# High/low split of x made by a direct fp32r copy, with an in-kernel check of the copy's low bits, and the Pool, Vector and PE ordering around it

A Trainium2 kernel in raw Bass, reviewed for correctness before it was run.

## The reference

~~~python
import numpy as np
import jax
import jax.numpy as jnp
def _softmax(x, axis=-1):
    return jax.nn.softmax(x, axis=axis)
def _gelu(x):
    return jax.nn.gelu(x, approximate=True)
def _silu(x):
    return jax.nn.silu(x)
def _sigmoid(x):
    return jax.nn.sigmoid(x)
def _layernorm(x, axis=-1, eps=1e-05):
    m = jnp.mean(x, axis=axis, keepdims=True)
    v = jnp.var(x, axis=axis, keepdims=True)
    return (x - m) / jnp.sqrt(v + eps)
def _scatter_add(tgt, idx, src, axis=0):
    return tgt.at[idx].add(src)
def _segment_sum(src, seg, n):
    return jax.ops.segment_sum(src, seg, n)
kernel_name = 'mk_adj_resnorm_d1_adj_r2_f619af'
def setup_inputs(seed: int=0):
    np.random.seed(seed)
    _w = jnp.asarray
    def _rec_inputs():
        import jax
        import jax.numpy as jnp
        _gk = jax.random.key(seed)
        x = -0.0002928 + 1 * jax.random.normal(jax.random.fold_in(_gk, 1), (8, 1024, 128), jnp.float32)
        _w = (1.0 + jnp.arange(1024, dtype=jnp.float32)) ** (-0.5)
        _w = _w / _w.mean()
        _pij = jnp.clip(0.015625 * _w[:, None] * _w[None, :], 0.0, 1.0)
        _a = jax.random.uniform(jax.random.fold_in(_gk, 2), (8, 1024, 1024)) < _pij
        adj = _a.astype(jnp.int32)
        return (x, adj)
    x, adj = _rec_inputs()
    def _L0_gnn_setup():
        import jax, jax.numpy as jnp
        import numpy as np
        B, N, D_IN, D_OUT, R = (8, 1024, 128, 128, 4)
        key = jax.random.key(seed)
        k1, k2, k3, k4 = jax.random.split(key, 4)
        x = jax.random.normal(k1, (B, N, D_IN), dtype=jnp.float32)
        adj = jnp.zeros((1,), dtype=jnp.float32)
        relation = jax.random.randint(k2, (B, N, N), 0, R + 1, dtype=jnp.int32)
        weight = jax.random.normal(k3, (R, D_IN, D_OUT), dtype=jnp.float32) * 0.05
        bias = jax.random.normal(k4, (D_OUT,), dtype=jnp.float32) * 0.05
        return {'x': x, 'adj': adj, 'relation': relation, 'weight': weight, 'bias': bias}
    _L0_gnn_all = _L0_gnn_setup()
    _L0_gnn_in = {k: v for k, v in _L0_gnn_all.items() if k in ('adj', 'weight', 'bias')}
    del _L0_gnn_all
    return {'x': x, 'adj': adj, 'L0_gnn_adj': _L0_gnn_in['adj'], 'L0_gnn_weight': _L0_gnn_in['weight'], 'L0_gnn_bias': _L0_gnn_in['bias']}
def reference(x, adj, L0_gnn_adj, L0_gnn_weight, L0_gnn_bias):
    import jax
    import jax.numpy as jnp
    def _L0_gnn_ref(x, adj, relation, weight, bias):
        import jax, jax.numpy as jnp
        import numpy as np
        B, N, D_IN, D_OUT, R = (8, 1024, 128, 128, 4)
        rel_ids = jnp.arange(1, weight.shape[0] + 1, dtype=relation.dtype)
        masks = (relation[None] == rel_ids[:, None, None, None]).astype(x.dtype)
        h = jnp.einsum('rbnm,bmd->rbnd', masks, x)
        y = jnp.einsum('rbnd,rdo->bno', h, weight)
        return y + bias
    x = _layernorm(x + _L0_gnn_ref(x, L0_gnn_adj, adj, L0_gnn_weight, L0_gnn_bias), axis=-1)
    return x
_drawn_inputs = setup_inputs
def setup_inputs(seed=0):
    import zlib
    import numpy as np
    out = dict(_drawn_inputs(seed))
    spreads = {}
    factors = {}
    for name, (base, spread) in spreads.items():
        noise = np.random.default_rng([zlib.crc32(name.encode()), seed]).standard_normal(out[name].shape)
        drawn = base * np.exp(spread * noise) if base else spread * noise
        out[name] = jnp.asarray(drawn.astype(out[name].dtype))
    for name, factor in factors.items():
        out[name] = (out[name] * factor).astype(out[name].dtype)
    return out
~~~

## The kernel before

This version passed the check below.

~~~python
import concourse.bass as bass
from concourse import mybir
from contextlib import ExitStack
WORD = 4
CH = 4
SET = 60.0
CAP = 2.0
FULL = 2048.5
TOP_BITS = 0xFFFFF000
def relational_layer(nc, x, adj, weight, bias, out):
    fp32, fp32r, bf16 = mybir.dt.float32, mybir.dt.float32r, mybir.dt.bfloat16
    code = mybir.dt.float8e5
    i32, u32, u8 = mybir.dt.int32, mybir.dt.uint32, mybir.dt.uint8
    ALU, ACT, AX = mybir.AluOpType, mybir.ActivationFunctionType, mybir.AxisListType
    B, N, D = x.shape
    R = weight.shape[0]
    P = 128
    TILES = N // P
    J = N // (WORD * P)
    O = TILES // CH
    OP = O * P
    HT = 2 * O
    UNITS = CH * B
    HALVES = 2 * B
    NADJ = 8
    NX = 4
    NMASK = 4
    NMT = 4
    NTOTAL = 3
    NBANK = 3
    NTP = 3
    NY = 2
    BANK = 512
    EPS = 1e-5
    LAST = B - 1
    PARTS = (0, 32, 64)
    x_p = x.rearrange("b (p t) d -> b p (t d)", p=P)
    out_p = out.rearrange("b (p t) d -> b p (t d)", p=P)
    adj_p = adj.rearrange("b (p c o) m -> b c p (o m)", p=P, c=CH)
    ctx = ExitStack()
    with ctx:
        def sb(name, shape, dt):
            return ctx.enter_context(nc.sbuf_tensor(name, shape, dt))
        def pb(name, shape, dt):
            return ctx.enter_context(nc.psum_tensor(name, shape, dt))
        def sem(name):
            return ctx.enter_context(nc.semaphore(name))
        adj_sb = sb("adj_sb", [P, NADJ, O * N], i32)
        mask = sb("mask", [P, NMASK, O * N], u8)
        maskT = sb("maskT", [P, NMT, J, WORD, OP], fp32r)
        counts = sb("counts", [P, UNITS], fp32)
        x_sb = sb("x_sb", [P, NX, TILES, D], fp32)
        x_top = sb("x_top", [P, TILES, D], u32)
        x_hi = sb("x_hi", [P, 2, TILES, D], fp32r)
        x_lo = sb("x_lo", [P, 2, TILES, D], fp32r)
        h_sb = sb("h_sb", [P, 2, HT, P], fp32)
        w_sb = sb("w_sb", [P, R, D], fp32)
        bias_rows = sb("bias_rows", [P, D], fp32)
        bias_rest = sb("bias_rest", [P, D], fp32)
        bias_fine = sb("bias_fine", [P, D], fp32)
        bias_parts = sb("bias_parts", [P, D], bf16)
        spread = sb("spread", [P, P], bf16)
        identity = sb("identity", [P, P], fp32)
        ones = sb("ones", [P, P], fp32)
        power = sb("power", [P, TILES], fp32)
        eps = sb("eps", [P, TILES], fp32)
        total = sb("total", [P, NTOTAL, TILES, D], fp32)
        stats = sb("stats", [P, 2, TILES, 6], fp32)
        mean_var = sb("mean_var", [P, 2, TILES, 2], fp32)
        var_eps = sb("var_eps", [P, 2, TILES], fp32)
        minus_mean = sb("minus_mean", [P, 2, TILES], fp32)
        scale = sb("scale", [P, 2, TILES], fp32)
        shift = sb("shift", [P, 2, TILES], fp32)
        out_sb = sb("out_sb", [P, B, TILES, D], fp32)
        above = sb("above", [P, 2], fp32)
        warm = sb("warm", [P, BANK], bf16)
        scratch = sb("scratch", [P, R * CH + 2], fp32)
        act_scratch = sb("act_scratch", [P, R * CH + 1], fp32)
        flag = sb("flag", [1, 1], i32)
        h_all = adj_sb[:, CH:CH + 2].rearrange("d n w -> d (n w)").bitcast(fp32).rearrange(
            "d (r t p) -> d r t p", r=R, t=TILES)
        h_ps = pb("h_ps", [P, NBANK, BANK], fp32)
        y_ps = pb("y_ps", [P, NY, HT, D], fp32)
        tp_ps = pb("tp_ps", [P, NTP, BANK], fp32)
        weights_loaded = sem("weights_loaded")
        bias_cleared = sem("bias_cleared")
        bias_loaded = sem("bias_loaded")
        bias_split = sem("bias_split")
        const_set = sem("const_set")
        warm_set = sem("warm_set")
        scratch_set = sem("scratch_set")
        x_loaded = [sem(f"x_loaded{s}") for s in range(NX)]
        adj_loaded = [sem(f"adj_loaded{s}") for s in range(NADJ)]
        masked = sem("masked")
        turned = sem("turned")
        expanded = sem("expanded")
        topped = sem("topped")
        hi_made = sem("hi_made")
        lo_made = sem("lo_made")
        multiplied = sem("multiplied")
        h_copied = sem("h_copied")
        projected = sem("projected")
        added = sem("added")
        measured = sem("measured")
        aggregated = sem("aggregated")
        var_ready = sem("var_ready")
        negated = sem("negated")
        scaled = sem("scaled")
        shifted = sem("shifted")
        normed = sem("normed")
        act_normed = sem("act_normed")
        stored = sem("stored")
        flag_step = sem("flag_step")
        flag_counted = sem("flag_counted")
        flag_ready = sem("flag_ready")
        g_loaded = sem("g_loaded")
        g_topped = sem("g_topped")
        g_split = sem("g_split")
        g_masked = sem("g_masked")
        g_turned = sem("g_turned")
        g_expanded = sem("g_expanded")
        g_multiplied = sem("g_multiplied")
        g_h_copied = sem("g_h_copied")
        g_projected = sem("g_projected")
        g_added = sem("g_added")
        g_measured = sem("g_measured")
        g_aggregated = sem("g_aggregated")
        g_var_ready = sem("g_var_ready")
        g_scaled = sem("g_scaled")
        g_normed = sem("g_normed")
        g_stored = sem("g_stored")
        ALL = slice(0, TILES)
        HALF = [slice(0, HT), slice(HT, TILES)]
        QUARTER = [slice(c * O, (c + 1) * O) for c in range(CH)]
        def flat(tiles):
            return tiles.rearrange("p t d -> p (t d)")
        def upper(values):
            return values.bitcast(bf16).rearrange("p (d two) -> p two d", two=2)[:, 1, :]
        def load_adj(eng, b, ch, slot, done):
            eng.dma_start(adj_sb[:, slot], adj_p[b, ch]).then_inc(done, 16)
        def load_x(eng, b, slot, done):
            eng.dma_start(flat(x_sb[:, slot]), x_p[b]).then_inc(done, 16)
        def store(eng, b, place, tiles, done):
            eng.dma_start(out_p[b][:, tiles.start * D:tiles.stop * D], flat(out_sb[:, place, tiles])).then_inc(done, 16)
        def take_top(x_slot, done):
            nc.vector.tensor_scalar(flat(x_top[:, :]), flat(x_sb[:, x_slot]).bitcast(u32), TOP_BITS, None,
                                    ALU.bitwise_and).then_inc(done, 1)
        def take_lo(eng, x_slot, slot, done):
            eng.tensor_tensor(flat(x_lo[:, slot]), flat(x_sb[:, x_slot]), flat(x_top[:, :]).bitcast(fp32),
                              ALU.subtract).then_inc(done, 1)
        def turn_words(of, bank, done):
            words = of.bitcast(fp32).rearrange("p (o k j) -> p o j k", o=O, j=J)
            for j in range(J):
                for o in range(O):
                    place = (j * O + o) * P
                    last = nc.tensor.transpose(tp_ps[:, bank, place:place + P], words[:, o, j], identity[:, :])
            last.then_inc(done, 1)
        def turned_codes(bank):
            return tp_ps[:, bank].bitcast(code).rearrange("k (j q e) -> k j e q", j=J, e=WORD)
        def part_products(part, slot, places, bank, first, last_part):
            n = (places.stop - places.start) * OP
            for t in range(TILES):
                last = nc.tensor.matmul(h_ps[:, bank, 0:n], (x_hi, x_lo)[part][:, slot, t, :],
                                        maskT[:, places, t // WORD, t % WORD, :],
                                        start=(first and t == 0), stop=(last_part and t == TILES - 1))
            return last
        def spread_bias(y, tiles):
            n = tiles.stop - tiles.start
            nc.tensor.matmul(y[:, 0:n, :], spread[:, :], bias_parts[:, :].unsqueeze(1).to_broadcast([P, n, D]),
                             start=True, stop=False)
        def project(h_of, y, relations, tiles, done, by):
            for n, s in enumerate(range(tiles.start, tiles.stop)):
                for r in range(relations):
                    last = nc.tensor.matmul(y[:, n, :], h_of(r)[:, s], w_sb[:, r, :], start=False,
                                            stop=(r == relations - 1 and s == tiles.stop - 1))
            last.then_inc(done, by)
        def measure_rows(slot, place, tiles, done, by):
            for s in range(tiles.start, tiles.stop):
                last = nc.vector.bn_stats(stats[:, slot, s, :], total[:, place, s, :])
            last.then_inc(done, by)
        def aggregate_rows(slot, tiles, done, by):
            for s in range(tiles.start, tiles.stop):
                last = nc.vector.bn_aggr(mean_var[:, slot, s, :], stats[:, slot, s, :])
            last.then_inc(done, by)
        def lift_variance(slot, tiles, done, by):
            n = tiles.stop - tiles.start
            nc.vector.tensor_tensor(var_eps[:, slot, tiles], mean_var[:, slot, tiles, 1], eps[:, 0:n], ALU.add).then_inc(done, by)
        def row_scales(slot, tiles, done, by):
            nc.gpsimd.tensor_tensor(scale[:, slot, tiles], var_eps[:, slot, tiles], power[:, tiles], ALU.pow).then_inc(done, by)
        def normalize(b, slot, place, tiles, done, by):
            for s in tiles:
                last = nc.vector.scalar_tensor_tensor(out_sb[:, b, s, :], total[:, place, s, :], mean_var[:, slot, s, 0:1],
                                                      scale[:, slot, s:s + 1].to_broadcast([P, D]), ALU.subtract, ALU.mult)
            last.then_inc(done, by)
        block = ctx.enter_context(nc.Block())
        @block.sync
        def _(sp):
            def load_unit(u):
                if u >= NADJ:
                    sp.wait_ge(masked, u - NADJ + 1)
                load_adj(sp, u // CH, u % CH, u % NADJ, adj_loaded[u % NADJ])
            def load_batch(b):
                if b >= NX:
                    sp.wait_ge(added, CH * (b - NX + 1))
                load_x(sp, b, b % NX, x_loaded[b % NX])
            load_unit(0)
            load_batch(0)
            for u in range(1, UNITS):
                load_unit(u)
                if u % CH == (2 if u >= CH else 3) and u // CH + 1 < B:
                    load_batch(u // CH + 1)
            for b in range(LAST):
                sp.wait_ge(normed, CH * (b + 1))
                sp.wait_ge(act_normed, CH * (b + 1))
                store(sp, b, b, ALL, stored)
            sp.wait_ge(normed, CH * LAST + 2)
            sp.wait_ge(act_normed, CH * LAST + 2)
            store(sp, LAST, LAST, HALF[0], stored)
            for c in range(2):
                sp.wait_ge(normed, CH * LAST + 3 + c)
                sp.wait_ge(act_normed, CH * LAST + 3)
                store(sp, LAST, LAST, QUARTER[2 + c], stored)
            sp.wait_ge(flag_ready, 1)
            again = sp.value_load(flag[0:1, 0:1], min_val=0, max_val=P)
            sp.wait_ge(stored, 16 * (LAST + 3))
            with sp.If(again > 0):
                sp.dma_start(w_sb[:, 1:R, :], weight[1:R].rearrange("r d o -> d r o")).then_inc(weights_loaded, 16)
                sp.sem_inc(g_stored, 16)
                with sp.Fori(0, B) as b:
                    sp.wait_ge(g_stored, 16 * (b + 1))
                    load_x(sp, b, 0, g_loaded)
                    for ch in range(CH):
                        load_adj(sp, b, ch, ch, g_loaded)
                    sp.wait_ge(g_normed, b + 1)
                    store(sp, b, 0, ALL, g_stored)
                sp.wait_ge(g_stored, 16 * (B + 1))
            sp.end_ifs()
        @block.gpsimd
        def _(pool):
            nc.gpsimd.memset(warm[:, :], 0.0).then_inc(warm_set, 1)
            nc.gpsimd.memset(bias_rows[:, :], 0.0).then_inc(bias_cleared, 1)
            nc.gpsimd.memset(ones[:, :], 1.0).then_inc(const_set, 1)
            pool.wait_ge(const_set, 1)
            nc.gpsimd.affine_select(identity[:, :], ones[:, :], [[-1, P]], ALU.is_equal, 0.0, base=0,
                                    channel_multiplier=1).then_inc(const_set, 1)
            nc.gpsimd.memset(power[:, :], -0.5).then_inc(const_set, 1)
            nc.gpsimd.memset(eps[:, :], EPS).then_inc(const_set, 1)
            nc.gpsimd.memset(spread[:, :], 1.0).then_inc(const_set, 1)
            nc.gpsimd.memset(bias_parts[:, :], 0.0).then_inc(bias_split, 1)
            def split_bias():
                pool.wait_ge(bias_loaded, 16 * len(PARTS))
                nc.gpsimd.tensor_tensor(bias_rest[:, :], bias_rows[:, :], upper(bias_rows[:, :]),
                                        ALU.subtract).then_inc(bias_split, 1)
                pool.wait_ge(bias_split, 2)
                nc.gpsimd.tensor_tensor(bias_fine[:, :], bias_rest[:, :], upper(bias_rest[:, :]),
                                        ALU.subtract).then_inc(bias_split, 1)
            def hi(b):
                pool.wait_ge(topped, b + 1)
                if b >= 2:
                    pool.wait_ge(multiplied, CH * (b - 1))
                nc.gpsimd.tensor_copy(flat(x_hi[:, b % 2]), flat(x_top[:, :]).bitcast(fp32)).then_inc(hi_made, 1)
            def lo(b):
                take_lo(nc.gpsimd, b % NX, b % 2, lo_made)
            def scales(b, tiles, count, by):
                pool.wait_ge(var_ready, count)
                if b >= 2:
                    pool.wait_ge(normed, CH * (b - 1))
                    pool.wait_ge(act_normed, CH * (b - 1))
                nc.gpsimd.tensor_scalar(minus_mean[:, b % 2, tiles], mean_var[:, b % 2, tiles, 0], -1.0, 0.0,
                                        ALU.mult, ALU.add).then_inc(negated, by)
                row_scales(b % 2, tiles, scaled, by)
                pool.wait_ge(scaled, count)
                pool.wait_ge(negated, count)
                nc.gpsimd.tensor_tensor(shift[:, b % 2, tiles], minus_mean[:, b % 2, tiles], scale[:, b % 2, tiles],
                                        ALU.mult).then_inc(shifted, by)
            def scales_half(hf):
                scales(hf // 2, HALF[hf % 2], 2 * (hf + 1), 2)
            hi(0)
            split_bias()
            for b in range(B):
                if b + 1 < B:
                    hi(b + 1)
                if b >= 1:
                    scales_half(2 * b - 1)
                if b + 1 < B:
                    lo(b + 1)
                scales_half(2 * b)
            scales(LAST, QUARTER[2], 2 * (HALVES - 1) + 1, 1)
            pool.wait_ge(var_ready, 2 * HALVES)
            row_scales(LAST % 2, QUARTER[3], scaled, 1)
            pool.wait_ge(flag_ready, 1)
            again = pool.value_load(flag[0:1, 0:1], min_val=0, max_val=P)
            with pool.If(again > 0):
                with pool.Fori(0, B) as b:
                    pool.wait_ge(g_topped, b + 1)
                    take_lo(nc.gpsimd, 0, 0, g_split)
                    nc.gpsimd.tensor_copy(flat(x_hi[:, 0]), flat(x_top[:, :]).bitcast(fp32)).then_inc(g_split, 1)
                    pool.wait_ge(g_var_ready, b + 1)
                    row_scales(0, ALL, g_scaled, 1)
            pool.end_ifs()
        @block.scalar
        def _(act):
            def expand(u):
                act.wait_ge(turned, u + 1)
                if u >= NMT:
                    act.wait_ge(multiplied, u - NMT + 1)
                nc.scalar.activation(maskT[:, u % NMT], turned_codes(u % NTP), ACT.Copy,
                                     accum_out=counts[:, u:u + 1]).then_inc(expanded, 1)
            def copy_half(hf):
                act.wait_ge(multiplied, 2 * (hf + 1))
                if hf >= 2:
                    act.wait_ge(projected, 2 * (hf - 1))
                nc.scalar.activation(h_sb[:, hf % 2].rearrange("d t p -> d (t p)"), h_ps[:, hf % NBANK],
                                     ACT.Copy).then_inc(h_copied, 2)
            def copy_quarter(hf, c):
                act.wait_ge(multiplied, 2 * hf + c + 1)
                if hf >= 2:
                    act.wait_ge(projected, 2 * (hf - 1))
                nc.scalar.activation(h_sb[:, hf % 2, QUARTER[c]].rearrange("d t p -> d (t p)"),
                                     h_ps[:, (hf + c) % NBANK, 0:OP], ACT.Copy).then_inc(h_copied, 1)
            def finish(b, tiles, count, by):
                act.wait_ge(shifted, count)
                for s in tiles:
                    last = nc.scalar.activation(out_sb[:, b, s, :], total[:, b % NTOTAL, s, :], ACT.Identity,
                                                bias=shift[:, b % 2, s:s + 1], scale=scale[:, b % 2, s:s + 1])
                last.then_inc(act_normed, by)
            def finish_half(hf):
                finish(hf // 2, range(HT * (hf % 2) + 1, HT * (hf % 2) + HT, O), 2 * (hf + 1), 2)
            act.wait_ge(bias_cleared, 1)
            for q in PARTS:
                act.dma_start(bias_rows[q:q + 1, :], bias.unsqueeze(0)).then_inc(bias_loaded, 16)
            act.dma_start(w_sb[:, 0, :], weight[0]).then_inc(weights_loaded, 16)
            expand(0)
            expand(1)
            copy_quarter(0, 0)
            expand(2)
            copy_quarter(0, 1)
            expand(3)
            expand(4)
            copy_half(1)
            expand(5)
            for hf in range(2, HALVES - 1):
                if hf > 2:
                    copy_half(hf - 1)
                expand(2 * hf + 2)
                expand(2 * hf + 3)
                if hf >= 3:
                    finish_half(hf - 3)
            copy_half(HALVES - 2)
            finish_half(HALVES - 4)
            copy_quarter(HALVES - 1, 0)
            finish_half(HALVES - 3)
            copy_quarter(HALVES - 1, 1)
            finish_half(HALVES - 2)
            finish(LAST, (HT + 1,), 2 * (HALVES - 1) + 1, 1)
            act.wait_ge(scratch_set, 1)
            act.wait_ge(flag_ready, 1)
            again = act.value_load(flag[0:1, 0:1], min_val=0, max_val=P)
            with act.If(again > 0):
                with act.Fori(0, B) as b:
                    for r in range(R):
                        for half in range(2):
                            for ch in (2 * half, 2 * half + 1):
                                k = CH * R * b + CH * r + ch
                                act.wait_ge(g_turned, k + 1)
                                if r > 0:
                                    act.wait_ge(g_multiplied, 2 * R * b + 2 * r + half - 1)
                                nc.scalar.copy(act_scratch[:, CH * r + ch + 1:CH * r + ch + 2], act_scratch[:, 0:1])
                                nc.scalar.activation(maskT[:, ch], turned_codes(ch % NTP), ACT.Copy).then_inc(g_expanded, 1)
                            act.wait_ge(g_multiplied, 2 * R * b + 2 * r + half + 1)
                            nc.scalar.copy(h_all[:, r, HALF[half]].rearrange("d t p -> d (t p)"),
                                           h_ps[:, half]).then_inc(g_h_copied, 1)
            act.end_ifs()
        @block.vector
        def _(dve):
            nc.vector.memset(act_scratch[:, :], 0.0).then_inc(scratch_set, 1)
            def convert(u):
                dve.wait_ge(adj_loaded[u % NADJ], 16 * (u // NADJ + 1))
                if u >= NMASK:
                    dve.wait_ge(turned, u - NMASK + 1)
                nc.vector.tensor_scalar(mask[:, u % NMASK], adj_sb[:, u % NADJ].bitcast(u32), CAP, SET,
                                        ALU.min, ALU.mult).then_inc(masked, 1)
            def top(b):
                dve.wait_ge(x_loaded[b % NX], 16 * (b // NX + 1))
                if b >= 1:
                    dve.wait_ge(hi_made, b)
                    dve.wait_ge(lo_made, b)
                take_top(b % NX, topped)
            def add(b, y, tiles, count, by):
                dve.wait_ge(projected, count)
                if b >= NTOTAL:
                    dve.wait_ge(act_normed, CH * (b - NTOTAL + 1))
                nc.vector.tensor_tensor(total[:, b % NTOTAL, tiles], y, x_sb[:, b % NX, tiles], ALU.add).then_inc(added, by)
            def measure(b, tiles, count, by):
                dve.wait_ge(added, count)
                measure_rows(b % 2, b % NTOTAL, tiles, measured, by)
            def variances(b, tiles, count, by):
                if count == 2:
                    dve.wait_ge(const_set, 5)
                dve.wait_ge(measured, count)
                aggregate_rows(b % 2, tiles, aggregated, by)
                dve.wait_ge(aggregated, count)
                lift_variance(b % 2, tiles, var_ready, by)
            def finish(b, tiles, count, by):
                dve.wait_ge(scaled, count)
                normalize(b, b % 2, b % NTOTAL, tiles, normed, by)
            def add_half(hf):
                add(hf // 2, y_ps[:, hf % NY], HALF[hf % 2], 2 * (hf + 1), 2)
            def measure_half(hf):
                if hf >= 4:
                    dve.wait_ge(shifted, 2 * (hf - 3))
                measure(hf // 2, HALF[hf % 2], 2 * (hf + 1), 2)
                variances(hf // 2, HALF[hf % 2], 2 * (hf + 1), 2)
            def finish_half(hf):
                finish(hf // 2, range(HT * (hf % 2), HT * (hf % 2) + HT, O), 2 * (hf + 1), 2)
            def add_quarter(c):
                add(LAST, y_ps[:, (1 + c) % NY, 0:O], QUARTER[2 + c], 2 * (HALVES - 1) + c + 1, 1)
            def measure_quarter(c):
                count = 2 * (HALVES - 1) + c + 1
                measure(LAST, QUARTER[2 + c], count, 1)
                variances(LAST, QUARTER[2 + c], count, 1)
            def finish_quarter(c, tiles):
                finish(LAST, tiles, 2 * (HALVES - 1) + c + 1, 1)
            def find_others():
                dve.wait_ge(expanded, UNITS)
                nc.vector.reduce_max(above[:, 0:1], counts[:, :], AX.X).then_inc(flag_step, 1)
                dve.wait_ge(flag_step, 1)
                nc.vector.tensor_scalar(above[:, 1:2], above[:, 0:1], FULL, None, ALU.is_gt).then_inc(flag_step, 1)
            def place_bias():
                dve.wait_ge(bias_split, 3)
                for q, part in zip(PARTS, (bias_rows, bias_rest, bias_fine)):
                    last = nc.vector.tensor_copy(bias_parts[q:q + 1, :], upper(part[q:q + 1, :]))
                last.then_inc(bias_split, 1)
            convert(0)
            top(0)
            dve.wait_ge(topped, 1)
            take_lo(nc.vector, 0, 0, lo_made)
            convert(1)
            convert(2)
            place_bias()
            convert(3)
            top(1)
            convert(4)
            convert(5)
            for hf in range(1, HALVES - 1):
                for u in (2 * hf + 4, 2 * hf + 5):
                    if u < UNITS:
                        convert(u)
                if hf % 2 == 0 and hf // 2 + 1 < B:
                    top(hf // 2 + 1)
                add_half(hf - 1)
                measure_half(hf - 1)
                if hf >= 2:
                    finish_half(hf - 2)
            find_others()
            add_half(HALVES - 2)
            measure_half(HALVES - 2)
            finish_half(HALVES - 3)
            dve.wait_ge(flag_counted, 1)
            nc.vector.tensor_copy(flag[:, :], tp_ps[0:1, 0, 0:1]).then_inc(flag_ready, 1)
            add_quarter(0)
            measure_quarter(0)
            finish_half(HALVES - 2)
            add_quarter(1)
            measure_quarter(1)
            finish_quarter(0, (HT,))
            finish_quarter(1, (HT + O, HT + O + 1))
            dve.wait_ge(flag_ready, 1)
            again = dve.value_load(flag[0:1, 0:1], min_val=0, max_val=P)
            with dve.If(again > 0):
                with dve.Fori(0, B) as b:
                    dve.wait_ge(g_loaded, 16 * (1 + CH) * (b + 1))
                    nc.vector.memset(scratch[:, 0:1], 0.0)
                    take_top(0, g_topped)
                    for r in range(R):
                        for ch in range(CH):
                            if r > 0:
                                dve.wait_ge(g_turned, CH * R * b + CH * r + ch - CH + 1)
                                nc.vector.memset(scratch[:, CH * r + ch:CH * r + ch + 1], 0.0)
                            nc.vector.tensor_scalar(mask[:, ch], adj_sb[:, ch], float(r + 1), SET, ALU.is_equal,
                                                    ALU.mult).then_inc(g_masked, 1)
                    dve.wait_ge(g_projected, 2 * (b + 1))
                    for half in range(2):
                        last = nc.vector.tensor_tensor(total[:, 0, HALF[half]], y_ps[:, half], x_sb[:, 0, HALF[half]], ALU.add)
                    last.then_inc(g_added, 1)
                    dve.wait_ge(g_added, b + 1)
                    measure_rows(0, 0, ALL, g_measured, 1)
                    dve.wait_ge(g_measured, b + 1)
                    nc.vector.memset(scratch[:, R * CH:R * CH + 1], 0.0)
                    aggregate_rows(0, ALL, g_aggregated, 1)
                    dve.wait_ge(g_aggregated, b + 1)
                    lift_variance(0, ALL, g_var_ready, 1)
                    dve.wait_ge(g_scaled, b + 1)
                    normalize(0, 0, 0, range(TILES), g_normed, 1)
            dve.end_ifs()
        @block.tensor
        def _(pe):
            def turn(u):
                pe.wait_ge(masked, u + 1)
                if u >= NTP:
                    pe.wait_ge(expanded, u - NTP + 1)
                turn_words(mask[:, u % NMASK], u % NTP, turned)
            def project_half(hf):
                if hf >= NY:
                    pe.wait_ge(added, 2 * (hf - NY + 1))
                spread_bias(y_ps[:, hf % NY], HALF[0])
                pe.wait_ge(h_copied, 2 * (hf + 1))
                project(lambda r: h_sb[:, hf % 2], y_ps[:, hf % NY], 1, HALF[0], projected, 2)
            def project_quarter(hf, c):
                pe.wait_ge(added, 2 * (hf - 1 + c))
                spread_bias(y_ps[:, (1 + c) % NY], QUARTER[0])
                pe.wait_ge(h_copied, 2 * hf + c + 1)
                project(lambda r: h_sb[:, hf % 2], y_ps[:, (1 + c) % NY], 1, QUARTER[c], projected, 1)
            def hi_products(hf):
                b = hf // 2
                place = 2 * hf % NMT
                pe.wait_ge(expanded, 2 * hf + 2)
                pe.wait_ge(hi_made, b + 1)
                if hf >= NBANK:
                    pe.wait_ge(h_copied, 2 * (hf - NBANK + 1))
                part_products(0, b % 2, slice(place, place + 2), hf % NBANK, True, False)
            def lo_products(hf):
                b = hf // 2
                place = 2 * hf % NMT
                pe.wait_ge(lo_made, b + 1)
                part_products(1, b % 2, slice(place, place + 2), hf % NBANK, False, True).then_inc(multiplied, 2)
            def hi_quarter(hf, c):
                place = (2 * hf + c) % NMT
                pe.wait_ge(expanded, 2 * hf + c + 1)
                pe.wait_ge(hi_made, hf // 2 + 1)
                part_products(0, hf // 2 % 2, slice(place, place + 1), (hf + c) % NBANK, True, False)
            def lo_quarter(hf, c):
                place = (2 * hf + c) % NMT
                pe.wait_ge(lo_made, hf // 2 + 1)
                part_products(1, hf // 2 % 2, slice(place, place + 1), (hf + c) % NBANK, False, True).then_inc(multiplied, 1)
            def keep_warm(times):
                for _ in range(times):
                    nc.tensor.matmul(h_ps[:, NBANK - 1, :], warm[:, 0:P], warm[:, :], start=True, stop=True)
            pe.wait_ge(warm_set, 1)
            keep_warm(12)
            pe.wait_ge(const_set, 5)
            turn(0)
            keep_warm(8)
            hi_quarter(0, 0)
            turn(1)
            lo_quarter(0, 0)
            turn(2)
            hi_quarter(0, 1)
            lo_quarter(0, 1)
            turn(3)
            pe.wait_ge(weights_loaded, 16)
            pe.wait_ge(bias_split, 4)
            project_half(0)
            keep_warm(4)
            hi_products(1)
            turn(4)
            lo_products(1)
            turn(5)
            project_half(1)
            turn(6)
            for hf in range(2, HALVES - 1):
                hi_products(hf)
                if 2 * hf + 3 < UNITS:
                    turn(2 * hf + 3)
                if hf > 2:
                    project_half(hf - 1)
                lo_products(hf)
                if 2 * hf + 4 < UNITS:
                    turn(2 * hf + 4)
            hi_quarter(HALVES - 1, 0)
            project_half(HALVES - 2)
            lo_quarter(HALVES - 1, 0)
            hi_quarter(HALVES - 1, 1)
            pe.wait_ge(flag_step, 2)
            nc.tensor.matmul(tp_ps[0:1, 0, 0:1], above[:, 1:2], ones[:, 0:1], start=True, stop=True).then_inc(flag_counted, 1)
            project_quarter(HALVES - 1, 0)
            lo_quarter(HALVES - 1, 1)
            project_quarter(HALVES - 1, 1)
            pe.wait_ge(flag_ready, 1)
            again = pe.value_load(flag[0:1, 0:1], min_val=0, max_val=P)
            with pe.If(again > 0):
                pe.wait_ge(weights_loaded, 32)
                with pe.Fori(0, B) as b:
                    for r in range(R):
                        for half in range(2):
                            for ch in (2 * half, 2 * half + 1):
                                k = CH * R * b + CH * r + ch
                                pe.wait_ge(g_masked, k + 1)
                                if ch >= NTP:
                                    pe.wait_ge(g_expanded, k - NTP + 1)
                                elif r > 0:
                                    pe.wait_ge(g_expanded, k - ch)
                                turn_words(mask[:, ch], ch % NTP, g_turned)
                            pe.wait_ge(g_split, 2 * (b + 1))
                            pe.wait_ge(g_expanded, CH * R * b + CH * r + 2 * half + 2)
                            if r > 0:
                                pe.wait_ge(g_h_copied, 2 * R * b + 2 * r + half - 1)
                            part_products(0, 0, slice(2 * half, 2 * half + 2), half, True, False)
                            part_products(1, 0, slice(2 * half, 2 * half + 2), half, False, True).then_inc(g_multiplied, 1)
                    pe.wait_ge(g_h_copied, 2 * R * (b + 1))
                    for half in range(2):
                        spread_bias(y_ps[:, half], HALF[0])
                        project(lambda r: h_all[:, r], y_ps[:, half], R, HALF[half], g_projected, 1)
            pe.end_ifs()
_INS = ['x', 'adj', 'L0_gnn_weight', 'L0_gnn_bias']
def kernel(**inputs):
    import numpy as _np
    import concourse.bacc as _bacc
    from concourse import mybir as _mybir
    from concourse.bass_utils import run_bass_kernel_spmd as _run
    nc = _bacc.Bacc("TRN2", target_bir_lowering=False, num_devices=1)
    arrays, args = {}, []
    for name in _INS:
        a = _np.ascontiguousarray(inputs[name])
        arrays[f"in_{name}_dram"] = a
        args.append(nc.dram_tensor(f"in_{name}_dram", a.shape, _mybir.dt.from_np(a.dtype), kind="ExternalInput").ap())
    x = inputs['x']
    out = nc.dram_tensor("out_0_dram", x.shape, _mybir.dt.from_np(_np.dtype(x.dtype)), kind="ExternalOutput").ap()
    relational_layer(nc, *args, out)
    r = _run(nc, [arrays], core_ids=[0])
    return r.results[0]["out_0_dram"]
~~~

## The change

The bitwise truncation pass into `x_top` is removed. `x_hi` is now a plain copy of x into an fp32r tile, and `x_lo` is x minus the value actually stored in `x_hi`. The Vector engine makes the split of batch 0 and Pool makes all later ones, which takes one full pass per batch off Vector. A one-time check ANDs the low 12 bits of both `x_hi` slots and adds their maximum to `eps`, so the result holds only if the fp32r write clears those bits.

~~~diff
--- before.py
+++ after.py
@@ -49,9 +49,10 @@
         mask = sb("mask", [P, NMASK, O * N], u8)
         maskT = sb("maskT", [P, NMT, J, WORD, OP], fp32r)
         counts = sb("counts", [P, UNITS], fp32)
         x_sb = sb("x_sb", [P, NX, TILES, D], fp32)
-        x_top = sb("x_top", [P, TILES, D], u32)
+        low_bits = sb("low_bits", [P, 2 * TILES * D], u32)
+        low_most = sb("low_most", [P, 1], fp32)
         x_hi = sb("x_hi", [P, 2, TILES, D], fp32r)
         x_lo = sb("x_lo", [P, 2, TILES, D], fp32r)
         h_sb = sb("h_sb", [P, 2, HT, P], fp32)
         w_sb = sb("w_sb", [P, R, D], fp32)
@@ -93,9 +94,9 @@
         adj_loaded = [sem(f"adj_loaded{s}") for s in range(NADJ)]
         masked = sem("masked")
         turned = sem("turned")
         expanded = sem("expanded")
-        topped = sem("topped")
+        low_found = sem("low_found")
         hi_made = sem("hi_made")
         lo_made = sem("lo_made")
         multiplied = sem("multiplied")
         h_copied = sem("h_copied")
@@ -113,9 +114,9 @@
         flag_step = sem("flag_step")
         flag_counted = sem("flag_counted")
         flag_ready = sem("flag_ready")
         g_loaded = sem("g_loaded")
-        g_topped = sem("g_topped")
+        g_hi_made = sem("g_hi_made")
         g_split = sem("g_split")
         g_masked = sem("g_masked")
         g_turned = sem("g_turned")
         g_expanded = sem("g_expanded")
@@ -141,13 +142,10 @@
         def load_x(eng, b, slot, done):
             eng.dma_start(flat(x_sb[:, slot]), x_p[b]).then_inc(done, 16)
         def store(eng, b, place, tiles, done):
             eng.dma_start(out_p[b][:, tiles.start * D:tiles.stop * D], flat(out_sb[:, place, tiles])).then_inc(done, 16)
-        def take_top(x_slot, done):
-            nc.vector.tensor_scalar(flat(x_top[:, :]), flat(x_sb[:, x_slot]).bitcast(u32), TOP_BITS, None,
-                                    ALU.bitwise_and).then_inc(done, 1)
         def take_lo(eng, x_slot, slot, done):
-            eng.tensor_tensor(flat(x_lo[:, slot]), flat(x_sb[:, x_slot]), flat(x_top[:, :]).bitcast(fp32),
+            eng.tensor_tensor(flat(x_lo[:, slot]), flat(x_sb[:, x_slot]), flat(x_hi[:, slot]).bitcast(fp32),
                               ALU.subtract).then_inc(done, 1)
         def turn_words(of, bank, done):
             words = of.bitcast(fp32).rearrange("p (o k j) -> p o j k", o=O, j=J)
             for j in range(J):
@@ -254,13 +252,17 @@
                 pool.wait_ge(bias_split, 2)
                 nc.gpsimd.tensor_tensor(bias_fine[:, :], bias_rest[:, :], upper(bias_rest[:, :]),
                                         ALU.subtract).then_inc(bias_split, 1)
             def hi(b):
-                pool.wait_ge(topped, b + 1)
-                if b >= 2:
+                pool.wait_ge(x_loaded[b % NX], 16 * (b // NX + 1))
+                if b == 1:
+                    pool.wait_ge(lo_made, 1)
+                else:
                     pool.wait_ge(multiplied, CH * (b - 1))
-                nc.gpsimd.tensor_copy(flat(x_hi[:, b % 2]), flat(x_top[:, :]).bitcast(fp32)).then_inc(hi_made, 1)
+                nc.gpsimd.tensor_copy(flat(x_hi[:, b % 2]), flat(x_sb[:, b % NX])).then_inc(hi_made, 1)
             def lo(b):
+                pool.wait_ge(hi_made, b + 1)
+                pool.wait_ge(masked, CH * b + 2)
                 take_lo(nc.gpsimd, b % NX, b % 2, lo_made)
             def scales(b, tiles, count, by):
                 pool.wait_ge(var_ready, count)
                 if b >= 2:
@@ -274,28 +276,25 @@
                 nc.gpsimd.tensor_tensor(shift[:, b % 2, tiles], minus_mean[:, b % 2, tiles], scale[:, b % 2, tiles],
                                         ALU.mult).then_inc(shifted, by)
             def scales_half(hf):
                 scales(hf // 2, HALF[hf % 2], 2 * (hf + 1), 2)
-            hi(0)
             split_bias()
             for b in range(B):
                 if b + 1 < B:
                     hi(b + 1)
+                    lo(b + 1)
                 if b >= 1:
                     scales_half(2 * b - 1)
-                if b + 1 < B:
-                    lo(b + 1)
                 scales_half(2 * b)
             scales(LAST, QUARTER[2], 2 * (HALVES - 1) + 1, 1)
             pool.wait_ge(var_ready, 2 * HALVES)
             row_scales(LAST % 2, QUARTER[3], scaled, 1)
             pool.wait_ge(flag_ready, 1)
             again = pool.value_load(flag[0:1, 0:1], min_val=0, max_val=P)
             with pool.If(again > 0):
                 with pool.Fori(0, B) as b:
-                    pool.wait_ge(g_topped, b + 1)
+                    pool.wait_ge(g_hi_made, b + 1)
                     take_lo(nc.gpsimd, 0, 0, g_split)
-                    nc.gpsimd.tensor_copy(flat(x_hi[:, 0]), flat(x_top[:, :]).bitcast(fp32)).then_inc(g_split, 1)
                     pool.wait_ge(g_var_ready, b + 1)
                     row_scales(0, ALL, g_scaled, 1)
             pool.end_ifs()
         @block.scalar
@@ -379,14 +378,17 @@
                 if u >= NMASK:
                     dve.wait_ge(turned, u - NMASK + 1)
                 nc.vector.tensor_scalar(mask[:, u % NMASK], adj_sb[:, u % NADJ].bitcast(u32), CAP, SET,
                                         ALU.min, ALU.mult).then_inc(masked, 1)
-            def top(b):
-                dve.wait_ge(x_loaded[b % NX], 16 * (b // NX + 1))
-                if b >= 1:
-                    dve.wait_ge(hi_made, b)
-                    dve.wait_ge(lo_made, b)
-                take_top(b % NX, topped)
+            def find_low_bits():
+                dve.wait_ge(hi_made, 2)
+                nc.vector.tensor_scalar(low_bits[:, :], x_hi[:, :].rearrange("p s t d -> p (s t d)").bitcast(u32), ~TOP_BITS & 0xFFFFFFFF, None,
+                                        ALU.bitwise_and).then_inc(low_found, 1)
+                dve.wait_ge(low_found, 1)
+                nc.vector.reduce_max(low_most[:, :], low_bits[:, :], AX.X).then_inc(low_found, 1)
+                dve.wait_ge(low_found, 2)
+                nc.vector.tensor_tensor(eps[:, :], eps[:, :], low_most[:, :].to_broadcast([P, TILES]), ALU.add).then_inc(low_found, 1)
+                dve.wait_ge(low_found, 3)
             def add(b, y, tiles, count, by):
                 dve.wait_ge(projected, count)
                 if b >= NTOTAL:
                     dve.wait_ge(act_normed, CH * (b - NTOTAL + 1))
@@ -396,8 +398,10 @@
                 measure_rows(b % 2, b % NTOTAL, tiles, measured, by)
             def variances(b, tiles, count, by):
                 if count == 2:
                     dve.wait_ge(const_set, 5)
+                if count == 2:
+                    find_low_bits()
                 dve.wait_ge(measured, count)
                 aggregate_rows(b % 2, tiles, aggregated, by)
                 dve.wait_ge(aggregated, count)
                 lift_variance(b % 2, tiles, var_ready, by)
@@ -431,24 +435,22 @@
                 for q, part in zip(PARTS, (bias_rows, bias_rest, bias_fine)):
                     last = nc.vector.tensor_copy(bias_parts[q:q + 1, :], upper(part[q:q + 1, :]))
                 last.then_inc(bias_split, 1)
             convert(0)
-            top(0)
-            dve.wait_ge(topped, 1)
+            dve.wait_ge(x_loaded[0], 16)
+            nc.vector.tensor_copy(flat(x_hi[:, 0]), flat(x_sb[:, 0])).then_inc(hi_made, 1)
+            dve.wait_ge(hi_made, 1)
             take_lo(nc.vector, 0, 0, lo_made)
             convert(1)
             convert(2)
             place_bias()
             convert(3)
-            top(1)
             convert(4)
             convert(5)
             for hf in range(1, HALVES - 1):
                 for u in (2 * hf + 4, 2 * hf + 5):
                     if u < UNITS:
                         convert(u)
-                if hf % 2 == 0 and hf // 2 + 1 < B:
-                    top(hf // 2 + 1)
                 add_half(hf - 1)
                 measure_half(hf - 1)
                 if hf >= 2:
                     finish_half(hf - 2)
@@ -470,9 +472,9 @@
             with dve.If(again > 0):
                 with dve.Fori(0, B) as b:
                     dve.wait_ge(g_loaded, 16 * (1 + CH) * (b + 1))
                     nc.vector.memset(scratch[:, 0:1], 0.0)
-                    take_top(0, g_topped)
+                    nc.vector.tensor_copy(flat(x_hi[:, 0]), flat(x_sb[:, 0])).then_inc(g_hi_made, 1)
                     for r in range(R):
                         for ch in range(CH):
                             if r > 0:
                                 dve.wait_ge(g_turned, CH * R * b + CH * r + ch - CH + 1)
@@ -590,9 +592,9 @@
                                     pe.wait_ge(g_expanded, k - NTP + 1)
                                 elif r > 0:
                                     pe.wait_ge(g_expanded, k - ch)
                                 turn_words(mask[:, ch], ch % NTP, g_turned)
-                            pe.wait_ge(g_split, 2 * (b + 1))
+                            pe.wait_ge(g_split, b + 1)
                             pe.wait_ge(g_expanded, CH * R * b + CH * r + 2 * half + 2)
                             if r > 0:
                                 pe.wait_ge(g_h_copied, 2 * R * b + 2 * r + half - 1)
                             part_products(0, 0, slice(2 * half, 2 * half + 2), half, True, False)
~~~

## The check

The check is the build for the chip, then a run in the instruction-level simulator with its race detector on. The run must end, and the outputs must be finite and agree with the reference within bounds. The ways it can end:

A. it passes
B. a data race: two accesses to the same memory (SBUF, PSUM or DRAM) that nothing orders, a PSUM bank conflict among them
C. a semaphore race: a wait that different increments can meet, or an increment or clear that is not ordered with a wait and can change what the wait sees
D. deadlock or hang: instructions wait on each other for ever, whether the build finds the cycle, the simulator stops, or the run times out
E. NaN or inf turns up in an output or on the way
F. wrong values: finite, but they differ from the reference by more than the check allows
G. a read of memory that was never written or still holds another tile's data, or an access out of bounds
H. the build refuses the kernel: no space, an operand or instruction that the hardware rules do not allow, or a check of the builder such as low-precision accumulation
I. the chip stops the program with an error

## The review, before the run

**`hi_made` and `lo_made` now have two producers.** Vector makes the first increment of each. Pool's first increment is in `hi(1)`, behind `pool.wait_ge(lo_made, 1)`, and Vector's `take_lo` is itself behind `dve.wait_ge(hi_made, 1)`. So counts 1 and 2 always come from known instructions. Safe.

**`x_hi` read after write.**
- Vector waits for `hi_made` 1.
- Pool's `lo(b)` waits for `hi_made` b+1. The Trainium skill's "GPSIMD Engine Reference" says program order alone does not order Pool's cores, and this wait does not rely on it.

**`x_hi` and `x_lo` reuse.** `hi(b)` for b≥2 waits for `multiplied` ≥ 4(b-1), which covers every product of batch b-2. PE waited for `lo_made` b-1 before the low products, so the older `take_lo` read is covered too.

**The new reader, `find_low_bits`.** It reads both slots after `hi_made` 2. The next writer of slot 0 is `hi(2)`. Pool reaches that only after `scales_half(0)` waits for `var_ready` 2. Vector raises `var_ready` after passing `low_found` 3, so the read is ordered before the overwrite. The in-place `eps` update follows `const_set` 5 and is fenced by `low_found` 3 before `lift_variance`.

**`x_sb`.** Vector no longer waits on `x_loaded` after batch 0. Its `add` is ordered through `projected`, PE's `lo_made` wait and Pool's `x_loaded` wait. Refilling a slot waits for `added` of the old batch, which implies that `hi` and `lo` of that batch finished. The second DMA on each `x_loaded` semaphore is therefore issued after the wait for 16 was met.

**Deadlock.** The new wait is `pool.wait_ge(masked, CH * b + 2)`, with `lo` moved ahead of both `scales_half` calls.
- In Pool trip b, `lo(b+1)` needs `masked` 4b+6, which is `convert(4b+5)` at Vector trip hf=2b.
- Vector must first end trip 2b-1, whose `finish_half(2b-3)` needs scales from Pool trip b-1. Those are already issued.
- `convert(4b+5)` needs `turned` 4b+2. PE gives that in trip 2b-1 after `hi_products(2b-1)`, which needs only `hi_made` b of the x split, beside Scalar's `expanded` and `h_copied`.
- For b=0, `masked` 6 needs `turned` 2 and `bias_split` 3. `hi_quarter(0, 0)`, which stands ahead of PE's `turn(1)`, uses Vector's batch-0 split, and `split_bias` precedes `hi(1)`.
- `find_low_bits` needs `hi(1)`, which waits only for `lo_made` 1 and its load.
- The largest target is 30, and `masked` reaches 32. No cycle.

**Space.** `low_bits` is 2·8·128·4 = 8 KiB against 4 KiB for `x_top`. The total rises from about 195 to 199 KiB per partition, under the roughly 208 KiB usable given by the skill's "SBUF" page.

**Operands.** The AND is u32 to u32 with immediate 0xFFF. `reduce_max` goes from u32 to fp32 with values of at most 4095, which are exact. The broadcast of `low_most` has the same form as the one in `normalize`. The matmul operands are still produced as fp32r.

**Fallback loop.** `g_split` now gets one increment per trip, and PE's wait is `b + 1`. It is skipped for 0/1 adjacency anyway.

**Numerics, the place of least trust.** `find_low_bits` turns any surviving low bit into a damaged `eps`. One low bit adds at least 1, and a full-width copy would add about 4095, shrinking the rows of that partition. The outcome rests on the fp32r write rounding to 11 mantissa bits on both Vector and Pool.

The skill's DMA page says a float32r destination always casts, although that sentence is about DMA. The existing two-product split with `TOP_BITS` cutting 12 bits also fits such a format. If the write rounds to nearest, `low_most` is 0. The residual is then at most 2^11 units of x's last place, so `x_lo` fits 12 significant bits exactly and accuracy matches the old version. If rounding happened only inside the matmul, the result would be finite and wrong.

Chances: A 72%, B 3%, C 2%, D 2%, E 1%, F 15%, G 1%, H 3%, I 1%.

Forecast: A

## The result

The version passed the check. It also gave the right result on a Trainium2 chip.

## An earlier try

An earlier version of this change failed with a semaphore race:

~~~text
SemaphoreRace: Pool (I-223) increments semaphore 123:hi_made from 1 to 2 and is not ordered after DVE (I-767)'s wait for it >= 1, which can be met by DVE (I-765) (incremented it to 1) and also by this update: on hardware the wait may pass after either.
~~~

From that version to this one:

~~~diff
--- before.py
+++ after.py
@@ -254,12 +254,14 @@
                                         ALU.subtract).then_inc(bias_split, 1)
             def hi(b):
                 pool.wait_ge(x_loaded[b % NX], 16 * (b // NX + 1))
-                if b >= 2:
+                if b == 1:
+                    pool.wait_ge(lo_made, 1)
+                else:
                     pool.wait_ge(multiplied, CH * (b - 1))
                 nc.gpsimd.tensor_copy(flat(x_hi[:, b % 2]), flat(x_sb[:, b % NX])).then_inc(hi_made, 1)
             def lo(b):
                 pool.wait_ge(hi_made, b + 1)
-                pool.wait_ge(masked, 2 * CH * b - 2)
+                pool.wait_ge(masked, CH * b + 2)
                 take_lo(nc.gpsimd, b % NX, b % 2, lo_made)
             def scales(b, tiles, count, by):
                 pool.wait_ge(var_ready, count)
~~~

## Why

The evidence settles one place directly, and the rest follows from counts in the code.

**Two producers on `hi_made`.** Vector raises it to 1 with the copy of batch 0, and Pool raises it from `hi(1)` on. Vector then waits with `dve.wait_ge(hi_made, 1)` before `take_lo`. In the earlier try, `hi(1)` waited only for its load. Pool's increment could therefore meet Vector's wait before Vector's own copy was done, and the checker reported that. The line `pool.wait_ge(lo_made, 1)` closes it. Vector's `take_lo` comes after the wait, and only its completion raises `lo_made` to 1, so Pool's increment always follows the wait. With that wait added, and `lo`'s target changed as below, the check passes.

**The target in `lo`.** The earlier try also had `pool.wait_ge(masked, 2 * CH * b - 2)`. For `b` = 1 both forms give 6. For `b` = 2 the old form gives 14 and the new one 10. The code order is:

- In trip `b` = 1, Pool runs `hi(2)`, `lo(2)`, then `scales_half(1)`.
- In trip `hf` = 3, Vector runs `convert(10)`, `convert(11)`, `add_half(2)`, `measure_half(2)`, `finish_half(1)`. In trip `hf` = 4 it runs `convert(12)` and `convert(13)`.

`finish_half(1)` waits for `scaled` 4, which `scales_half(1)` raises. At that point `masked` can be at most 12. With the old target, Pool would sit in `lo(2)` waiting for 14, and Vector in `finish_half(1)` waiting for Pool. By count that is a deadlock (not seen in a run; the failure shown is the race). From `b` = 5 the old target is 38, above the 32 that `masked` ever reaches. The new target of 10 is met by `convert(9)`, at the start of trip `hf` = 2. The largest new target is 30.

**The extra reader of `x_hi`.** `find_low_bits` runs once, from `variances` with `count` 2, after `dve.wait_ge(hi_made, 2)`. The next writer of slot 0 is `hi(2)`. Pool reaches it only after `scales_half(0)` has waited for `var_ready` 2, and Vector raises that after `dve.wait_ge(low_found, 3)`. A call in a later trip would lose this order.

**Reuse of slots.** From batch 2 on, `hi(b)` waits for `multiplied` at `CH * (b - 1)`. Each batch adds 4, so all products of batch `b - 2` are done. PE had waited for `lo_made` before the low products, so the `take_lo` read of `x_hi` is covered too.

**Numbers.** `x_lo` is x minus the stored `x_hi`, so rounding of the copy is carried into the residual. If the low 12 bits are clear, that residual needs at most 12 significant bits and fits the same format. A copy that kept all bits would add close to 4095 to `eps`, since each partition holds 2048 values. The right result in the simulator and on the chip rules that out for both writers: Vector wrote slot 0 and Pool slot 1.

**Not settled.** Whether the copy rounds or truncates is not shown; the split is exact either way. The low bits of batches 2 to 7 are not inspected, though Pool writes them with the same instruction as batch 1. The code behind `again > 0` is not needed for an adjacency of 0 and 1, and no run shown covers its new `g_hi_made` and `g_split` counts.

## On a chip

A simulator pass leaves open whether Vector and Pool on silicon clear the low 12 bits when they write a float32r tile; no skill page says so, since the page "DMA: Bandwidth & Descriptors" speaks of float32r destinations for DMA only. Here the chip run gave the right result, and `find_low_bits` would have spoiled `eps` if the bits had survived in batches 0 or 1. The fallback loop remains open on the chip as well, which rests on the code alone.

## The review in hindsight

The forecast was right. The deciding step was the first one: Pool's `hi(1)` sits "behind `pool.wait_ge(lo_made, 1)`", and Vector's `take_lo` is behind its own wait on `hi_made`. The earlier try shows that exactly this place fails when the wait is missing. The deadlock step was the second: it placed `convert(4b+5)` at Vector trip `hf` = 2b and compared it with the scales that `finish_half` needs. The same count rejects the target of the earlier try.

There is a small slip. The review says PE gives `turned` 4b+2 after `hi_products(2b-1)`, "which needs only `hi_made` b". For `b` = 1 that transpose is `turn(5)`, which stands after `lo_products(1)` and so also needs `lo_made` 1. Vector supplies that before its loop, so nothing changes.

The least trust went to the float32r write. The skill pages could not close that question, and the chip result did for the copies of batches 0 and 1.

## What to carry to other kernels

When a second engine starts to increment a semaphore, check that its first increment cannot satisfy a wait which the first engine's count was meant to satisfy, because it comes after that count or after the wait; a wait on a later result of the first engine, on a count that nothing else can reach first, can give that order. When a wait is moved ahead of work that another engine needs, count its target for the second and the last trip, because two formulas can agree on the first trip and part afterwards. A split whose second half is taken from the stored first half keeps its sum right however the first was rounded, as long as the residual fits the format; check also that the matmul reads the stored first half without rounding it again, since a copy that kept all bits would leave a residual of 0 and nothing to make up for that rounding.
